# A change to a kernel

A Trainium2 kernel in raw Bass. Each change is traced through the code before it is run; then its result is given, and at the end why.

## The inputs

From the reference program:

~~~python
kernel_name = 'mk_early_fusion_d2_tok_img256_r4_02622d'
~~~

The reference program's inputs, by name, type and shape:

~~~text
x: float32 [8, 3, 64, 64]
txt: float32 [8, 77, 64]
L0_tok_ln1_g: float32 [192]
L0_tok_ln1_b: float32 [192]
L0_tok_W1: float32 [192, 64]
L0_tok_b1: float32 [64]
L0_tok_ln2_g: float32 [64]
L0_tok_ln2_b: float32 [64]
L0_tok_Wp1: float32 [64, 64]
L0_tok_bp1: float32 [64]
L0_tok_lnp_g: float32 [64]
L0_tok_lnp_b: float32 [64]
L0_tok_Wp2: float32 [64, 64]
L0_tok_bp2: float32 [64]
L0_attn_ln_g: float32 [64]
L0_attn_ln_b: float32 [64]
L0_attn_w_qkv: float32 [64, 768]
L0_attn_w_out: float32 [256, 64]
L0_attn_b_out: float32 [64]
L0_attn_res_kernel: float32 [8, 1, 33, 1]
L0_ffn_Wr: float32 [64, 8]
L0_ffn_br: float32 [8]
L0_ffn_ln_g: float32 [8, 64]
L0_ffn_ln_b: float32 [8, 64]
L0_ffn_W1: float32 [8, 64, 256]
L0_ffn_b1: float32 [8, 256]
L0_ffn_W2: float32 [8, 256, 64]
L0_ffn_b2: float32 [8, 64]
L1_attn_e: float32 [4, 512, 64]
L1_attn_p: float32 [512, 64]
L1_attn_ln_scale: float32 [64]
L1_attn_W_q: float32 [8, 64, 64]
L1_attn_W_k: float32 [8, 64, 64]
L1_attn_W_v: float32 [8, 64, 64]
L1_attn_W_o: float32 [64, 512]
L1_attn_gamma: float32 [1, 8, 1, 1]
L1_ffn_sW1: float32 [64, 64]
L1_ffn_sb1: float32 [64]
L1_ffn_sW2: float32 [64, 128]
L1_ffn_sb2: float32 [128]
L1_ffn_sW3: float32 [128, 64]
L1_ffn_sb3: float32 [64]
L1_ffn_eW1: float32 [4, 64, 128]
L1_ffn_eb1: float32 [4, 128]
L1_ffn_eW2: float32 [4, 128, 64]
L1_ffn_eb2: float32 [4, 64]
L1_ffn_eW3: float32 [4, 64, 64]
L1_ffn_eb3: float32 [4, 64]
L1_ffn_gW: float32 [64, 4]
L1_ffn_gb: float32 [4]
~~~

## The kernel

This version passes the check below. Parts that the changes do not touch are left out, as marked.

~~~python
from contextlib import ExitStack
import numpy as np
import concourse.bass as bass
from concourse import mybir
F32 = mybir.dt.float32
F32R = mybir.dt.float32r
ALU = mybir.AluOpType
ACT = mybir.ActivationFunctionType
AX = mybir.AxisListType
B = 8
D = 64
NI = 64
NX = 77
# ... lines 14 to 16 left out
PAD = -N % LM
GRP = (N + PAD) // LM
ZL = PAD // GRP
NL = LM - ZL + 1
U = NI + NX + 1
UT = U // 2
KP = 96
UL = U + KP
H = 8
DH = 32
SC = DH ** -0.5
# ... lines 28 to 30 left out
NP = 270
TT = 90
NT = 3
SW = NL + DH
ITERS = 6
EPS = 1e-5
# ... lines 37 to 41 left out
C_ID, C_CEN, C_AVG, C_AVP, C_D, C_NS, C_IOTA, C_EPS, C_EPS2, C_DV, C_KW, C_II, C_SEL = (
    0, 128, 192, 320, 448, 539, 571, 579, 580, 581, 582, 584, 648)
C_W = 648 + E0 // 2 * 128
def shape_constants():
# ... lines 46 to 48 left out
    c[:D, C_AVG:C_AVG + D] = 1.0 / D
    c[D:, C_AVG + D:C_AVG + 2 * D] = 1.0 / D
# ... lines 51 to 56 left out
    c[:, C_EPS] = EPS
    c[:, C_EPS2] = EPS * EPS
# ... lines 59 to 88 left out
def program(nc, xpatch, txt, w1, ln1, vec, mat, wide, const, out):
    with ExitStack() as ctx:
        def sb(name, shape, dt=F32):
            return ctx.enter_context(nc.sbuf_tensor(name, shape, dt))
        sems = {}
        def sem(name):
            if name not in sems:
                sems[name] = nc.alloc_semaphore(name=name)
            return sems[name]
# ... lines 98 to 101 left out
        PS = ctx.enter_context(nc.psum_tensor("PS", [128, 8, 512], F32))
        CO = sb("CO", [128, C_W])
        VE = sb("VE", [128, V_W])
        MA = sb("MA", [128, W_E1])
        WI = sb("WI", [128, X_W])
        W1A = sb("W1A", [128, D])
        W1B = sb("W1B", [D, D])
        G1A = sb("G1A", [128, 2])
        G1B = sb("G1B", [D, 2])
        ident = CO[:, C_ID:C_ID + 128]
        NG = sb("NG", [128, H + 2])
        FB1 = sb("FB1", [128, 2 * E0])
        WU = sb("WU", [1, 1])
        WH = sb("WH", [128, Y_W], F32R)
        WL = sb("WL", [128, Y_W], F32R)
        SEL = sb("SEL", [128, E0 // 2 * 128], F32R)
        RC = sb("RC", [NL, 1])
        RCK = sb("RCK", [NL, 1])
        HT = sb("HT", [KP, B, NP])
        first = ExitStack()
        def fs(name, shape, dt=F32):
            return first.enter_context(nc.sbuf_tensor(name, shape, dt))
        TAP = fs("TAP", [128, HALO + 1, D])
        HU = fs("HU", [KP, B, U])
        XL = fs("XL", [D, B, U])
        HX = fs("HX", [D, B, U])
        XAP = fs("XAP", [KP, B, UL])
        XC = fs("XC", [128, B, CW])
        AA = fs("AA", [KP, B, H, NL])
        CM = fs("CM", [NL, B, H])
        s_load = sem("loaded")
        def col(t, c, p=128, n=1):
            return t[0:p, c:c + n]
        def at(i, n, k):
            return i * n + (k + 1)
        def started(eng, names):
            for name in names:
                eng.sem_inc(sem(name), 1)
        def nxt(i, o, n, k):
            return i * n + (o * n + k + 1)
        FREE = {"d_cl": 4, "d_e": 3, "d_pv": 3, "d_res": 1}
        def atb(name, i, o, n, k):
            return i * (2 * n) + (o * n + k + 1 + FREE.get(name, 0))
        def batches(eng, body):
            with eng.Fori(0, B // 2 - 1) as i:
                body(i, 0, True)
                body(i, 1, True)
            body(B // 2 - 1, 0, True)
            body(B // 2 - 1, 1, False)
        def warm(function):
            nc.scalar.activation(WU[:, :], CO[0:1, 0:1], function)
        def need(eng, *waits):
# ... lines 154 to 160 stand in the diff
                last = nc.tensor.matmul(PS[o:o + D, c // 2, 0:width], CO[0:KP, C_CEN:C_CEN + D], src(c),
# ... lines 162 to 193 stand in the diff
            return S.enter_context(nc.sbuf_tensor(name, shape, dt))
        XA0 = ts("XA0", [128, 512])
        XA1 = ts("XA1", [D, 512])
        XC0 = ts("XC0", [128, 512])
        XC1 = ts("XC1", [D, 512])
        XQ0 = ts("XQ0", [128, 512])
        XQ1 = ts("XQ1", [D, 512])
        XS = ts("XS", [128, 512])
        TK = ts("TK", [KP, 512])
        TN = ts("TN", [D, 512])
        MB = ts("MB", [128, W_W - W_E1])
# ... lines 205 to 211 stand in the diff
        def half_tk(c):
            return TK[:, c * TS // 2:(c + 1) * TS // 2]
        FILL_HU, FILL_XC = 3, 4
        TAP_BANKS = (6, 7, 2)
        with nc.Block() as block:
            @block.sync
            def _(sp):
                sp.dma_start(XA0[:, :], xpatch[0:128, :]).then_inc(sem("patches"), 16)
                sp.dma_start(XA1[:, :], xpatch[128:PF, :]).then_inc(sem("patches"), 16)
                sp.dma_start(CO[:, 0:C_SEL], const[:, 0:C_SEL]).then_inc(sem("patches"), 16)
                sp.dma_start(G1A[:, :], ln1[0:128, :]).then_inc(s_load, 16)
                sp.dma_start(G1B[:, :], ln1[128:PF, :]).then_inc(s_load, 16)
                sp.dma_start(W1A[:, :], w1[0:128, :]).then_inc(s_load, 16)
                sp.dma_start(W1B[:, :], w1[128:PF, :]).then_inc(s_load, 16)
                sp.dma_start(VE[:, :], vec).then_inc(s_load, 16)
                sp.dma_start(CO[:, C_SEL:C_W], const[:, C_SEL:C_W]).then_inc(s_load, 16)
                sp.dma_start(HU[0:D, :, NI:NI + NX], txt.rearrange("f (b n) -> f b n", b=B)).then_inc(s_load, 16)
                sp.wait_ge(sem("seq_built"), 2)
                flat = XC[:, :, :].rearrange("p b w -> p (b w)")
                sp.dma_start(flat[D:128, 0:B * CW - 1], flat[0:D, 1:B * CW]).then_inc(sem("seq_shift"), 16)
                sp.wait_ge(sem("seq_shift"), 16)
            @block.scalar
            def _(act):
                act.wait_ge(sem("patches"), 48)
                act.dma_start(WI[:, :], wide).then_inc(sem("wides"), 16)
                act.dma_start(MA[:, :], mat[:, 0:W_E1]).then_inc(sem("mats"), 16)
                act.dma_start(MB[:, :], mat[:, W_E1:W_W]).then_inc(sem("more_mats"), 16)
                act.wait_ge(sem("p_cent"), 2)
                nc.scalar.activation(XQ0[:, :], XC0[:, :], ACT.Square)
                nc.scalar.activation(XQ1[:, :], XC1[:, :], ACT.Square).then_inc(sem("p_sq"), 1)
                act.wait_ge(sem("p_var"), 1)
                nc.scalar.activation(XS[:, :], PS[:, 1, :], ACT.Sqrt, bias=col(CO, C_EPS)).then_inc(sem("p_std"), 1)
                ln_act(act, "t2", 2, TS // 2, [False])
                ln_act(act, "tp", 2, TS // 2, [False])
                act.wait_ge(sem("tp_aff"), 1)
                nc.scalar.activation(TN[:, :], XA1[:, :], ACT.Silu).then_inc(sem("silu"), 1)
                ln_act(act, "a", 4, 2 * U, [False, True])
                act.wait_ge(sem("wvo_mm"), 1)
                nc.scalar.mul(WVO[:, :, :], PS[:, 5, :].rearrange("p (h o) -> p h o", h=H),
                              VE[:, V_LS:V_LS + 1]).then_inc(sem("wvo"), 1)
                for c in range(5):
                    act.wait_ge(sem("tap_mm"), c + 1)
                    k = 8 if c < 4 else 2
                    src = PS[:, TAP_BANKS[c % 3], 0:k * D].rearrange("p (j e o) -> p j e o", e=2, o=D)
                    nc.scalar.copy(TAP[0:D, 4 * c:4 * c + k // 2, :], src[0:D, :, 0, :])
                    nc.scalar.copy(TAP[D:128, 4 * c:4 * c + k // 2, :],
                                   src[D:128, :, 1, :]).then_inc(sem("tap_out"), 1)
                act.wait_ge(sem("pool_raw"), 2)
                nc.scalar.mul(XAP[0:D, :, U + 1:U + NL], XAP[0:D, :, U + 1:U + NL], 1.0 / GRP).then_inc(sem("pooled"), 1)
            @block.gpsimd
            def _(pool):
                for k, pad in enumerate((TK[D:KP, :], HU[D:KP, :, :], HU[0:D, :, U - 1:U], XC[:, :, :],
                                         XAP[D:KP, :, :], XAP[0:D, :, U - 1:U + 1], XAP[0:D, :, U + NL:UL],
                                         AA[D:KP, :, :, :], HT[0:D, :, N:NP], HT[D:KP, :, :],
# ... lines 266 to 269 left out
                for t in range(2):
                    wo = WI[:, X_WO + t * D:X_WO + (t + 1) * D].unsqueeze(1).broadcast_to([128, TAPS, D])
                    kd = WI[:, X_KD + t * TAPS:X_KD + (t + 1) * TAPS].unsqueeze(2).broadcast_to([128, TAPS, D])
# ... lines 273 to 275 left out
                pool.wait_ge(sem("more_mats"), 16)
                pool.wait_ge(s_load, 16 * 7)
                nc.gpsimd.tensor_copy(SEL[:, :], CO[:, C_SEL:C_SEL + E0 // 2 * 128])
                for o in range(0, 2 * E0, 4):
                    nc.gpsimd.tensor_tensor(MF[:, o * 128:(o + 4) * 128].rearrange("p (e n) -> p e n", e=2),
                                            MB[:, M_F1 + o * 128:M_F1 + (o + 4) * 128].rearrange("p (e n) -> p e n", e=2), VE[:, V_FG + o // 2:V_FG + o // 2 + 2].unsqueeze(2)
                                            .broadcast_to([128, 2, EH]), ALU.mult)
                nc.gpsimd.tensor_scalar(MB[:, M_Q:M_Q + 2 * H * D], MB[:, M_Q:M_Q + 2 * H * D],
                                        VE[:, V_LS:V_LS + 1], None, ALU.mult).then_inc(sem("wqk"), 1)
                for k, (y, w, n) in enumerate(((Y_S1, MA[:, W_S1:W_E1], Y_E1), (Y_E1, MB[:, 0:Y_F1 - Y_E1], Y_F1 - Y_E1),
                                               (Y_F1, MF[:, :], E0 * EH))):
                    pool.wait_ge(sem("wqk"), 1 + k)
                    nc.gpsimd.tensor_copy(WH[:, y:y + n], w).then_inc(sem("w_high"), 1)
                    pool.wait_ge(sem("w_high"), k + 1)
                    nc.gpsimd.tensor_tensor(WL[:, y:y + n], w, WH[:, y:y + n], ALU.subtract
                                            ).then_inc(sem("wqk"), 1)
                pool.wait_ge(sem("wvo"), 1)
                wvo = WVO[:, :, :].rearrange("p h o -> p (h o)")
                nc.gpsimd.tensor_copy(WH[:, Y_VO:Y_W], wvo).then_inc(sem("w_high"), 1)
                pool.wait_ge(sem("w_high"), 4)
                nc.gpsimd.tensor_tensor(WL[:, Y_VO:Y_W], wvo, WH[:, Y_VO:Y_W], ALU.subtract).then_inc(sem("wqk"), 1)
            @block.tensor
            def _(pe):
                pe.wait_ge(sem("patches"), 48)
                avp = CO[:, C_AVP:C_AVP + 128]
                nc.tensor.matmul(PS[:, 0, :], avp, XA0[:, :], start=True, stop=False)
                nc.tensor.matmul(PS[:, 0, :], avp[0:D, :], XA1[:, :], start=False, stop=True).then_inc(sem("p_mean"), 1)
                pe.wait_ge(sem("p_sq"), 1)
                nc.tensor.matmul(PS[:, 1, :], avp, XQ0[:, :], start=True, stop=False)
                nc.tensor.matmul(PS[:, 1, :], avp[0:D, :], XQ1[:, :], start=False, stop=True).then_inc(sem("p_var"), 1)
                pe.wait_ge(sem("p_aff"), 2)
                pe.wait_ge(s_load, 16 * 7)
                nc.tensor.matmul(PS[0:D, 2, :], W1A[:, :], XC0[:, :], start=True, stop=False)
                nc.tensor.matmul(PS[0:D, 2, :], W1B[:, :], XC1[:, :], start=False, stop=True).then_inc(sem("tok1"), 1)
                pe.wait_ge(sem("zeroed"), FILL_HU)
                ln_pe(pe, "t2", half_tk, (sem("tok1_b"), 1), 2, TS // 2)
                pe.wait_ge(sem("t2_aff"), 1)
                pe.wait_ge(sem("mats"), 16)
                nc.tensor.matmul(PS[0:D, 3, :], MA[0:D, W_P1:W_P1 + D], TN[:, :], start=True, stop=True).then_inc(sem("tok2"), 1)
# ... lines 315 to 322 stand in the diff
                        last = nc.tensor.matmul(PS[o * D:(o + 1) * D, 5, h * D:(h + 1) * D],
                                                MB[0:D, M_VT + h * D:M_VT + (h + 1) * D],
                                                MB[0:D, M_OT + h * D:M_OT + (h + 1) * D], start=True, stop=True)
                last.then_inc(sem("wvo_mm"), 1)
                pe.wait_ge(sem("wok"), 2)
                for c in range(5):
                    w = 512 if c < 4 else 2 * D
                    if c >= 3:
                        pe.wait_ge(sem("tap_out"), c - 2)
                    for t in range(2):
                        last = nc.tensor.matmul(PS[:, TAP_BANKS[c % 3], 0:w], WI[:, X_WVT + t * 128:X_WVT + (t + 1) * 128],
                                                WOK[:, t, c * 512:c * 512 + w], start=t == 0, stop=t == 1)
                    last.then_inc(sem("tap_mm"), 1)
                for j in range(2 * E0):
                    last = nc.tensor.matmul(PS[:, 3, j:j + 1], MB[0:D, M_F1 + j * 128:M_F1 + (j + 1) * 128],
                                            VE[0:D, V_FB + j // 2:V_FB + j // 2 + 1], start=True, stop=True)
                last.then_inc(sem("fb1_mm"), 1)
            @block.vector
            def _(dve):
                v = nc.vector
                dve.wait_ge(sem("p_mean"), 1)
                v.tensor_tensor(XC0[:, :], XA0[:, :], PS[:, 0, :], ALU.subtract).then_inc(sem("p_cent"), 1)
                v.tensor_tensor(XC1[:, :], XA1[:, :], PS[0:D, 0, :], ALU.subtract).then_inc(sem("p_cent"), 1)
                dve.wait_ge(sem("p_std"), 1)
                v.reciprocal(XQ0[:, :], XS[:, :]).then_inc(sem("p_rstd"), 1)
                dve.wait_ge(sem("p_rstd"), 1)
                v.tensor_tensor(XA0[:, :], XC0[:, :], XQ0[:, :], ALU.mult).then_inc(sem("p_norm"), 1)
                v.tensor_tensor(XA1[:, :], XC1[:, :], XQ0[0:D, :], ALU.mult).then_inc(sem("p_norm"), 1)
                dve.wait_ge(sem("p_norm"), 2)
                dve.wait_ge(s_load, 16 * 7)
                v.tensor_scalar(XC0[:, :], XA0[:, :], G1A[:, 0:1], G1A[:, 1:2], ALU.mult, ALU.add).then_inc(sem("p_aff"), 1)
                v.tensor_scalar(XC1[:, :], XA1[:, :], G1B[:, 0:1], G1B[:, 1:2], ALU.mult, ALU.add).then_inc(sem("p_aff"), 1)
                dve.wait_ge(sem("tok1"), 1)
                v.tensor_scalar(TK[0:D, :], PS[0:D, 2, :], VE[0:D, V_B1:V_B1 + 1], None, ALU.add).then_inc(sem("tok1_b"), 1)
                ln_dve(dve, "t2", 2, TS // 2, [lambda c: TN[:, c * TS // 2:(c + 1) * TS // 2]])
                dve.wait_ge(sem("t2_done"), 2)
                v.tensor_scalar(TN[:, :], TN[:, :], VE[0:D, V_G2:V_G2 + 1], VE[0:D, V_B2:V_B2 + 1], ALU.mult, ALU.add
                                ).then_inc(sem("t2_aff"), 1)
                dve.wait_ge(sem("tok2"), 1)
# ... lines 362 to 368 left out
                v.tensor_scalar(HU[0:D, :, 0:NI], PS[0:D, 4, :].rearrange("p (b n) -> p b n", b=B),
                                VE[0:D, V_BP2:V_BP2 + 1], None, ALU.add).then_inc(sem("stream"), 1)
                flat = lambda t, c: t[:, 2 * c:2 * c + 2, :].rearrange("p b n -> p (b n)")
                ln_dve(dve, "a", 4, 2 * U, [lambda c: flat(XL, c), lambda c: flat(HX, c)])
                dve.wait_ge(sem("a_done"), 8)
                v.tensor_scalar(XAP[0:D, :, 0:U - 1], HX[:, :, 0:U - 1], VE[0:D, V_GA:V_GA + 1], VE[0:D, V_BA:V_BA + 1],
# ... lines 375 to 377 left out
                v.tensor_copy(XC[0:D, :, HALO:HALO + COPIES * NI].rearrange("p b (r n) -> p b r n", r=COPIES),
                              XAP[0:D, :, 0:NI].unsqueeze(2).broadcast_to([D, B, COPIES, NI])).then_inc(sem("seq_built"), 1)
                v.tensor_copy(XC[0:D, :, HALO + COPIES * NI:HALO + N], XAP[0:D, :, NI:NI + NX]).then_inc(sem("seq_built"), 1)
                dve.wait_ge(sem("seq_built"), 2)
                first = GRP - PAD % GRP
                v.tensor_reduce(XAP[0:D, :, U + 1:U + 2], XC[0:D, :, HALO:HALO + first], AX.X, ALU.add
                                ).then_inc(sem("pool_raw"), 1)
                v.tensor_reduce(XAP[0:D, :, U + 2:U + NL],
                                XC[0:D, :, HALO + first:HALO + N].rearrange("p b (j t) -> p b j t", t=GRP),
                                AX.X, ALU.add).then_inc(sem("pool_raw"), 1)
                v.scalar_tensor_tensor(out=HX[:, :, :], in0=HU[0:D, :, :], scalar=VE[0:D, V_BO:V_BO + 1], in1=XL[:, :, :],
# ... lines 389 to 395 left out
        S = ExitStack()
# ... lines 397 to 403 left out
        E3 = ts("E3", [KP, H, U])
# ... lines 405 to 410 left out
        PT = ts("PT", [KP, 2, H, U])
# ... lines 412 to 416 left out
        OO = ts("OO", [128, 2, U])
# ... lines 418 to 420 left out
        def ss(name, shape):
            return short.enter_context(nc.sbuf_tensor(name, shape, F32))
# ... lines 423 to 428 left out
        with nc.Block() as block:
# ... lines 430 to 435 left out
            def _(pool):
                for k, pad in enumerate(pads):
# ... lines 438 to 440 left out
            def _(pe):
                def proj(i, o):
                    need(pe, ("n_qk", nxt(i, o, 1, 0)))
                    for j in range(4):
                        last = nc.tensor.matmul(PS[:, 0, j * KP:(j + 1) * KP],
                                                MA[0:KP, W_QKV + j * 128:W_QKV + (j + 1) * 128],
                                                XAP[:, bass.ds(i + o, 1), U:UL].rearrange("p a n -> p (a n)"),
# ... lines 448 to 464 left out
                with pe.Fori(0, B // 2) as i:
                    for o in range(2):
                        need(pe, ("n_a", i * 2 + (o + 2)), ("n_cm", at(i, 2, o)))
                        for q in range(2):
                            last = nc.tensor.matmul(PS[0:NL, 4 + 2 * o + q, 0:4 * NL], CO[0:KP, C_D:C_D + NL],
# ... lines 470 to 473 left out
            def _(act):
                warm(ACT.Exp)
                def copied(i, o):
                    need(act, ("n_proj", nxt(i, o, 1, 1)))
                    nc.scalar.copy(QL[:, :, :], PS[:, 0, 0:4 * KP].rearrange("p (j n) -> p j n", j=4)
                                   ).then_inc(sem("n_qk"), 1)
                def exps(i):
                    need(act, ("n_sub", at(i, 1, 1)), ("n_a", at(i, 1, 0)))
                    nc.scalar.activation(EE[:, :, :], DD[:, :, :], ACT.Exp, scale=SC).then_inc(sem("n_exp"), 1)
# ... lines 483 to 489 left out
            def _(dve):
                v = nc.vector
                score = PS[0:NL, 1:5, 0:2 * KP].rearrange("p r (k n) -> p r k n", k=2)[:, :, :, 0:NL]
                with dve.Fori(0, B) as i:
# ... lines 494 to 497 left out
                    v.tensor_tensor(DD[:, :, :].rearrange("p (k r) n -> p r k n", k=2), score,
                                    MX[:, :].rearrange("p (k r) -> p r k", k=2).unsqueeze(3).broadcast_to([NL, 4, 2, NL]),
# ... lines 500 to 506 left out
                    v.reciprocal(ZZ[:, 2, :], ZZ[:, 1, :]).then_inc(sem("n_z"), 1)
                    v.tensor_scalar(EE[:, :, 0], EE[:, :, 0], ROOT, None, ALU.mult).then_inc(sem("n_e0"), 1)
                    need(dve, ("n_z", at(i, 4, 3)))
                    v.tensor_scalar(ZZ[:, 3, :], ZZ[:, 2, :], CO[0:NL, C_DV:C_DV + 1], None, ALU.mult
                                    ).then_inc(sem("n_z"), 1)
                    need(dve, ("n_z", at(i, 4, 4)), ("n_e0", at(i, 1, 1)))
                    v.tensor_tensor(AA[0:NL, i, :, :], EE[:, :, :], ZZ[:, 3, :].unsqueeze(2).broadcast_to([NL, H, NL]),
# ... lines 514 to 527 left out
                v.reciprocal(RC[:, :], MX2[:, 0, 0:1]).then_inc(sem("n_rc"), 1)
# ... lines 529 to 536 left out
        SMALL = slice(NL, SW)
        with nc.Block() as block:
# ... lines 539 to 543 left out
            def _(pe):
                def front(i, o, k):
# ... lines 546 to 560 left out
                    elif k in (2, 3):
                        for u in (2 * k - 4, 2 * k - 3):
# ... lines 563 to 569 left out
                            nc.tensor.matmul(PS[0:KP, u % 3, 0:2 * U].rearrange("p (g n) -> p g n", g=2),
                                             QM[:, u // 2, U:UL], KM[:, u // 2, u % 2 * 2:u % 2 * 2 + 2, 0:U],
                                             start=True, stop=True).then_inc(sem("f_s3"), 1)
                    elif k in (4, 5):
                        for u in (2 * k - 8, 2 * k - 7):
# ... lines 575 to 578 left out
                            nc.tensor.matmul(PS[0:UT, (u + 1) % 3, 0:4 * KP].rearrange("p (g n) -> p g n", g=4),
                                             QM[:, u // 2, u % 2 * UT:(u % 2 + 1) * UT], KM[:, u // 2, :, U:UL],
                                             start=True, stop=True).then_inc(sem("f_s1"), 1)
                    elif k in (6, 7):
                        for u in (2 * k - 12, 2 * k - 11):
# ... lines 584 to 587 left out
                            for g in range(2):
                                for t in range(2):
                                    c = (2 * g + t) * KP
                                    last = nc.tensor.transpose(PS[0:UT, (u + 2) % 3, c:c + KP],
                                                               E3[:, 2 * u + g, t * UT:(t + 1) * UT], ident[0:KP, 0:KP])
# ... lines 593 to 600 left out
                    elif k in (10, 11):
                        for u in ((0, 1) if k == 10 else (2,)):
# ... lines 603 to 606 left out
                            for h in range(3 * u, min(3 * u + 3, H)):
                                for t in range(2):
                                    c = h % 3 * U + t * UT
                                    last = nc.tensor.transpose(PS[0:NL, (u + 1) % 3, c:c + KP], P1[:, 2 * h + t, :],
                                                               ident[0:KP, 0:KP])
# ... lines 612 to 625 left out
                def body(i, o, ahead):
# ... lines 627 to 654 left out
                    for h in range(H):
                        r, hh = h % 4, h // 4
                        last = nc.tensor.matmul(PS[32 * r:32 * r + 32, 6, hh * U:(hh + 1) * U], UU[:, h, :], PT[:, o, h, :],
# ... lines 658 to 660 left out
                    for t in range(2):
                        wo = WI[:, X_WO + t * D:X_WO + (t + 1) * D]
                        nc.tensor.matmul(PS[0:D, 3, 0:COPIES * NI], wo,
                                         OO[:, t, 0:NI].unsqueeze(1).broadcast_to([128, COPIES, NI]),
# ... lines 665 to 674 left out
            def _(act):
                def front(i, o, k):
                    a = o % 2
                    if k == 0:
                        need(act, ("f_pq", atb("f_pq", i, o, 1, 1)))
                        nc.scalar.copy(QM[:, :, :], PS[:, 0, 0:2 * UL].rearrange("p (j n) -> p j n", j=2)
                                       ).then_inc(sem("f_q"), 1)
                        need(act, ("f_pk", atb("f_pk", i, o, 1, 1)))
                        for r in (2, 3):
                            rows = slice(32 * r, 32 * r + 32)
                            last = nc.scalar.copy(KM[rows, :, r, :], PS[rows, 1, 0:2 * UL].rearrange("p (j n) -> p j n", j=2))
                        last.then_inc(sem("f_ka"), 1)
                    elif k in (2, 3):
                        for u in (2 * k - 4, 2 * k - 3):
                            need(act, ("f_nm3", atb("f_nm3", i, o, 4, u + 1)))
                            for g in range(2):
                                h = 2 * u + g
                                last = nc.scalar.activation(E3[0:NL, h, :], PS[0:NL, u % 3, g * U:(g + 1) * U], ACT.Exp,
                                                            scale=SC, bias=M3[:, h:h + 1], accum_out=Z3[:, 1, h:h + 1])
                            last.then_inc(sem("f_e3"), 1)
                    elif k in (6, 7):
                        if k == 6:
                            need(act, ("f_sub1", atb("f_sub1", i, o, 4, 4)))
                            nc.scalar.activation(E1_[:, :, :, :], E1_[:, :, :, :], ACT.Exp, scale=SC).then_inc(sem("f_e1"), 1)
                        for u in (2 * k - 12, 2 * k - 11):
                            need(act, ("f_t3", atb("f_t3", i, o, 4, u + 1)))
                            nc.scalar.copy(P3[0:UT, 2 * u:2 * u + 2, :, :].rearrange("p g t n -> p (g t n)"),
                                           PS[0:UT, (u + 2) % 3, 0:4 * KP]).then_inc(sem("f_p3"), 1)
                    elif k in (10, 11):
                        for u in ((0, 1) if k == 10 else (2,)):
                            need(act, ("f_t1", atb("f_t1", i, o, 3, u + 1)))
                            n = min(3, H - 3 * u)
                            nc.scalar.copy(PT[0:NL, a, 3 * u:3 * u + n, :].rearrange("p g n -> p (g n)"),
                                           PS[0:NL, (u + 1) % 3, 0:n * U]).then_inc(sem("f_pt"), 1)
                def body(i, o, ahead):
                    for q in range(2):
# ... lines 711 to 713 left out
                        nc.scalar.copy(ST[0:NL, 4 * q:4 * q + 4, SMALL], both[:, :, SMALL]).then_inc(sem("f_y0"), 1)
# ... lines 715 to 727 left out
                    nc.scalar.copy(OO[:, :, :], PS[:, 6, 0:2 * U].rearrange("p (t n) -> p t n", t=2)).then_inc(sem("f_oo"), 1)
# ... lines 729 to 733 left out
            def _(pool):
                def front(i, o, k):
# ... lines 736 to 742 left out
                    elif k == 8:
                        need(pool, ("f_z1", atb("f_z1", i, o, 3, 3)), ("f_e10", atb("f_e10", i, o, 1, 1)))
                        nc.gpsimd.tensor_tensor(P1[0:UT, :, :], E1_[:, :, :, :].rearrange("p h t n -> p (h t) n"),
                                                Z1[:, 2, :].unsqueeze(2).broadcast_to([UT, 2 * H, NL]),
# ... lines 747 to 766 left out
            def _(dve):
                v = nc.vector
                def front(i, o, k):
                    a = o % 2
                    if k == 0:
                        need(dve, ("f_pk", atb("f_pk", i, o, 1, 1)))
                        for r in (0, 1):
                            rows = slice(32 * r, 32 * r + 32)
                            last = v.tensor_copy(KM[rows, :, r, :], PS[rows, 1, 0:2 * UL].rearrange("p (j n) -> p j n", j=2))
                        last.then_inc(sem("f_kd"), 1)
                    elif k == 1:
                        need(dve, ("f_v", atb("f_v", i, o, 1, 1)))
                        v.tensor_tensor(VU[0:UT, :, :], PS[0:UT, 2, :].rearrange("p (t n) -> p t n", t=2),
                                        CO[0:UT, C_KW:C_KW + 2].unsqueeze(2).broadcast_to([UT, 2, H * DH]),
                                        ALU.mult).then_inc(sem("f_vu"), 1)
                    elif k in (2, 3):
                        for u in (2 * k - 4, 2 * k - 3):
                            s3 = PS[0:NL, u % 3, 0:2 * U].rearrange("p (g n) -> p g n", g=2)
# ... lines 785 to 789 left out
                    elif k in (4, 5):
                        for u in (2 * k - 8, 2 * k - 7):
# ... lines 792 to 795 left out
                            v.tensor_tensor(E1_[:, u // 2 * 4:u // 2 * 4 + 4, u % 2, :], s1,
                                            M1[:, u, :].unsqueeze(2).broadcast_to([UT, 4, NL]),
# ... lines 798 to 805 left out
                    elif k == 7:
                        e1 = E1_[:, :, :, :].rearrange("p h t n -> p (h t) n")
                        need(dve, ("f_z1", atb("f_z1", i, o, 3, 2)))
                        v.reciprocal(Z1[:, 2, :], Z1[:, 1, :]).then_inc(sem("f_z1"), 1)
# ... lines 810 to 812 left out
                    elif k == 8:
# ... lines 814 to 817 left out
                        v.scalar_tensor_tensor(out=Z3[:, 3, :], in0=E3[0:NL, :, U - 1], scalar=float(PAD - 1), in1=Z3[:, 2, :],
                                               op0=ALU.mult, op1=ALU.add).then_inc(sem("f_z3"), 1)
                    elif k == 9:
                        need(dve, ("f_z3", atb("f_z3", i, o, 4, 3)))
                        v.reciprocal(Z3[:, 0, :], Z3[:, 3, :]).then_inc(sem("f_z3"), 1)
                        need(dve, ("f_z3", atb("f_z3", i, o, 4, 4)))
                        v.tensor_scalar(Z3[:, 2, :], Z3[:, 0, :], CO[0:NL, C_DV:C_DV + 1], None, ALU.mult
                                        ).then_inc(sem("f_r3"), 1)
                        need(dve, ("f_w", atb("f_w", i, o, 1, 1)), ("f_r3", atb("f_r3", i, o, 1, 1)))
                        v.tensor_tensor(AS[0:NL, a, :, SMALL], PS[0:NL, 0, 0:H * DH].rearrange("p (g n) -> p g n", g=H),
                                        Z3[:, 2, :].unsqueeze(2).broadcast_to([NL, H, DH]), ALU.mult).then_inc(sem("f_w0"), 1)
                def body(i, o, ahead):
# ... lines 830 to 853 left out
                    v.tensor_tensor(flat(HT[0:D, b, 0:COPIES * NI]).rearrange("p (r n) -> p r n", r=COPIES),
                                    PS[0:D, 3, 0:COPIES * NI].rearrange("p (r n) -> p r n", r=COPIES),
                                    flat(HX[:, b, 0:NI]).unsqueeze(1).broadcast_to([D, COPIES, NI]), ALU.add
                                    ).then_inc(sem("f_hx"), 1)
                    v.tensor_tensor(flat(HT[0:D, b, COPIES * NI:N]), PS[0:D, 3, COPIES * NI:N], flat(HX[:, b, NI:NI + NX]),
                                    ALU.add).then_inc(sem("f_hx"), 1)
                    need(dve, ("f_hx", atb("f_hx", i, o, 2, 2)))
                    v.tensor_tensor(flat(HT[0:D, b, 0:N]), PS[D:128, 3, 0:N], flat(HT[0:D, b, 0:N]), ALU.add
# ... lines 862 to 868 left out
        first.close()
        XM = sb("XM", [128, B + 1, NP], F32R)
        XR = sb("XR", [D, B, NP])
        XN = sb("XN", [D, B, NP])
        WR = sb("WR", [TT, B * NT, E0])
        WT = sb("WT", [128, B, NP], F32R)
        def chunk(t, c, p=D):
            return t[0:p, :, :].rearrange("p b n -> p (b n)")[:, CH * c:CH * (c + 1)]
        def router_pe(pe, tag, weights, n, ready):
            pe.wait_ge(*ready)
# ... lines 879 to 882 left out
        def router_turn(pe, tag, n):
            pe.wait_ge(sem(tag + "_w"), 1)
            for k in range(B * NT):
                last = nc.tensor.transpose(PS[0:n, 1 + k // 5, k % 5 * TT:(k % 5 + 1) * TT], WR[:, k, 0:n],
                                           ident[0:TT, 0:TT])
            last.then_inc(sem(tag + "_turned"), 1)
        def router_act(act, tag, n, gates):
# ... lines 890 to 895 left out
            for q in range(5):
                w = min(5, B * NT - 5 * q) * TT
                nc.scalar.copy(WT[0:n, :, :].rearrange("p b n -> p (b n)")[:, 5 * TT * q:5 * TT * q + w],
                               PS[0:n, 1 + q, 0:w]).then_inc(sem(tag + "_wt"), 1)
        def router_dve(dve, tag, bias, n, gates):
            v = nc.vector
            K = B * NT
# ... lines 903 to 907 left out
            wide = lambda x: x.unsqueeze(2).broadcast_to([TT, K, n])
            iota = CO[0:TT, C_IOTA:C_IOTA + n].unsqueeze(1).broadcast_to([TT, K, n])
            L, D_, T, O1, O2 = (x[:, :, 0:n] for x in (RL, RD, RT, R1, R2))
            dve.wait_ge(sem(tag + "_logit"), 1)
            step(v.tensor_tensor(L, PS[0:TT, 7, 0:K * n].rearrange("p (k n) -> p k n", n=n),
                                 bias.unsqueeze(1).broadcast_to([TT, K, n]), ALU.add))
            step(v.tensor_reduce(RM[:, 0, :], L, AX.X, ALU.max))
            v.tensor_tensor(D_, L, wide(RM[:, 0, :]), ALU.subtract).then_inc(sem(tag + "_sub"), 1)
            top = RM[:, 0, :]
            for k, hot in enumerate((O1, O2)):
                step(v.tensor_tensor(T, L, wide(top), ALU.is_lt))
                step(v.scalar_tensor_tensor(out=T, in0=T, scalar=100.0, in1=iota, op0=ALU.mult, op1=ALU.add))
                step(v.tensor_reduce(RM[:, 1, :], T, AX.X, ALU.min))
                step(v.tensor_tensor(hot, iota, wide(RM[:, 1, :]), ALU.is_equal))
                if k == 0:
                    step(v.scalar_tensor_tensor(out=L, in0=hot, scalar=-1e30, in1=L, op0=ALU.mult, op1=ALU.add))
                    step(v.tensor_reduce(RM[:, 2, :], L, AX.X, ALU.max))
                    top = RM[:, 2, :]
            step(v.tensor_tensor(O1, O1, O2, ALU.add))
            dve.wait_ge(sem(tag + "_exp"), 1)
            if gates:
                step(v.tensor_reduce(RM[:, 1, :], RE[:, :, 0:n], AX.X, ALU.add))
                step(v.reciprocal(RM[:, 2, :], RM[:, 1, :]))
                step(v.tensor_tensor(T, RE[:, :, 0:n], wide(RM[:, 2, :]), ALU.mult))
                v.tensor_tensor(D_, T, wide(RM[:, 2, :]), ALU.subtract).then_inc(sem(tag + "_gsub"), 1)
                dve.wait_ge(sem(tag + "_gexp"), 1)
            step(v.tensor_tensor(T, RE[:, :, 0:n], O1, ALU.mult))
            step(v.tensor_reduce(RM[:, 1, :], T, AX.X, ALU.add))
            step(v.reciprocal(RM[:, 2, :], RM[:, 1, :]))
            v.tensor_tensor(WR[:, :, 0:n], T, wide(RM[:, 2, :]), ALU.mult).then_inc(sem(tag + "_w"), 1)
            for q in range(5):
                dve.wait_ge(sem(tag + "_wt"), q + 1)
                w = min(5, K - 5 * q) * TT
                part = WT[:, :, :].rearrange("p b n -> p (b n)")[:, 5 * TT * q:5 * TT * q + w]
                v.tensor_tensor(part[32:32 + n, :], PS[0:n, 1 + q, 0:w], part[0:n, :], ALU.subtract)
        def split_pool(pool, tag, src, done):
            for c in range(NCH):
                pool.wait_ge(sem(tag + "_done"), done(c))
                nc.gpsimd.tensor_copy(chunk(XM, c), chunk(src, c)).then_inc(sem(tag + "_high"), 1)
                pool.wait_ge(sem(tag + "_high"), c + 1)
                nc.gpsimd.tensor_tensor(XM[D:128, :, :].rearrange("p b n -> p (b n)")[:, CH * c:CH * (c + 1)],
                                        chunk(src, c), chunk(XM, c), ALU.subtract).then_inc(sem(tag + "_low"), 1)
                pool.wait_ge(sem(tag + "_low"), c + 1)
        RL, RD, RT, R1, R2, RE = (sb(n, [TT, B * NT, E0]) for n in ("RL", "RD", "RT", "R1", "R2", "RE"))
        RM = sb("RM", [TT, 3, B * NT])
# ... lines 953 to 963 stand in the diff
            def _(pool):
                nc.gpsimd.memset(WT[:, :, :].bitcast(F32), 0.0).then_inc(sem("clear"), 1)
                pool.wait_ge(sem("clear"), 1)
                nc.gpsimd.memset(XM[:, B, :].bitcast(F32), 0.0).then_inc(sem("clear"), 1)
                pool.wait_ge(sem("clear"), 2)
                split_pool(pool, "b", XN, lambda c: NCH + c + 1)
            @block.scalar
            def _(act):
                ln_act(act, "b", NCH, CH, [False, True])
                act.wait_ge(sem("clear"), 1)
                router_act(act, "r", E0, False)
            @block.vector
            def _(dve):
                ln_dve(dve, "b", NCH, CH, [lambda c: chunk(XR, c), lambda c: chunk(XN, c)])
                router_dve(dve, "r", WI[0:TT, X_BR:X_BR + E0], E0, False)
        phase_over()
        kept = ExitStack()
        YA = kept.enter_context(nc.sbuf_tensor("YA", [128, B, NP], F32))
        S = ExitStack()
        GE = ts("GE", [128, 2 * E0, NP])
        YW = ts("YW", [128, 4, NP])
        WB = ts("WB", [128, 2, NP])
        YS = ts("YS", [128, 2, NP])
        PAIRS = E0 // 2
        AHEAD = 4
        with nc.Block() as block:
            @block.sync
            def _(sp):
                started(sp, LOOP3)
                sp.sem_inc(sem("m_y"), PAIRS)
                sp.sem_inc(sem("m_started"), 1)
            def y_at(i, k):
                return at(i, PAIRS, k) + PAIRS
            @block.tensor
            def _(pe):
                def hidden(x, j):
                    nc.tensor.matmul(PS[:, j % AHEAD, 0:NP], WH[:, Y_F1 + j * 128:Y_F1 + (j + 1) * 128], x,
                                     start=True, stop=False)
                    nc.tensor.matmul(PS[:, j % AHEAD, 0:NP], WL[:, Y_F1 + j * 128:Y_F1 + (j + 1) * 128], x,
# ... lines 1003 to 1025 left out
            def _(act):
                warm(ACT.Gelu)
                with act.Fori(0, B) as i:
                    for j in range(2 * E0):
                        need(act, ("m_h", at(i, 2 * E0, j + 1)), ("m_y", y_at(i, j // 4 + 1 - PAIRS)))
                        nc.scalar.activation(GE[:, j, :], PS[:, j % AHEAD, 0:NP], ACT.Gelu, bias=FB1[:, j:j + 1]
# ... lines 1032 to 1054 left out
        S = ExitStack()
# ... lines 1056 to 1065 left out
        with nc.Block() as block:
            @block.tensor
            def _(pe):
                for c in range(NCH):
                    if c >= 2:
                        pe.wait_ge(sem("halves_in"), c - 1)
                    nc.tensor.matmul(PS[0:D, 6 + c % 2, 0:CH], CO[:, C_II:C_II + D], chunk(YA, c, 128),
                                     start=True, stop=True).then_inc(sem("halves"), 1)
                ln_pe(pe, "c", lambda c: chunk(HT, c, KP), (sem("halves_in"), NCH), NCH, CH)
            @block.gpsimd
            def _(pool):
                for k, (rows, value) in enumerate(((XK[:, :].bitcast(F32), 0.0), (KA[D:128, :, :, :], 0.25))):
# ... lines 1078 to 1080 left out
            def _(act):
                ln_act(act, "c", NCH, CH, [True])
                for c in range(NCH):
                    act.wait_ge(sem("c_done"), c + 1)
                    nc.scalar.copy(chunk(XM, c), chunk(XN, c)).then_inc(sem("c_high"), 1)
            @block.vector
            def _(dve):
                for c in range(NCH):
                    dve.wait_ge(sem("halves"), c + 1)
                    nc.vector.tensor_tensor(chunk(HT, c), PS[0:D, 6 + c % 2, 0:CH], chunk(HT, c), ALU.add
                                            ).then_inc(sem("halves_in"), 1)
                ln_dve(dve, "c", NCH, CH, [lambda c: chunk(XN, c)])
                for c in range(NCH):
                    dve.wait_ge(sem("c_high"), c + 1)
                    nc.vector.tensor_tensor(XM[D:128, :, :].rearrange("p b n -> p (b n)")[:, CH * c:CH * (c + 1)],
                                            chunk(XN, c), chunk(XM, c), ALU.subtract)
# ... lines 1097 to 1100 left out
        with nc.Block() as block:
# ... lines 1102 to 1123 left out
            def _(pe):
                def split_product(out_, y, m, x, swap=False):
                    for k, w in enumerate((WH, WL)):
# ... lines 1127 to 1129 left out
                def norms(i, o, p):
# ... lines 1131 to 1133 left out
                    for t in range(2):
                        c = NP + t * H + 2 * p
                        nc.tensor.matmul(PS[:, bank, c:c + 2], SQ[:, p, t * 128:(t + 1) * 128], CO[:, C_NS:C_NS + 2],
                                         start=True, stop=True)
                    for h in (2 * p, 2 * p + 1):
                        r, c = h % 4, NP + 2 * H + h // 4
                        last = nc.tensor.matmul(PS[32 * r:32 * r + 32, bank, c:c + 1],
                                                SQ[:, p, 256:288], CO[:, C_NS + h % 2:C_NS + h % 2 + 1],
                                                start=True, stop=True)
                    last.then_inc(sem("d_norm"), 1)
                def front(i, o, s):
                    if s < PAIRS:
# ... lines 1146 to 1153 left out
                        if s:
                            norms(i, o, s - 1)
# ... lines 1156 to 1158 left out
                    elif s == VT1:
                        need(pe, ("d_sq", atb("d_sq", i, o, PAIRS, PAIRS)))
                        split_product(PS[:, 6, :], Y_VO, H * D, XK[:, 128:256], True).then_inc(sem("d_v"), 1)
                        norms(i, o, PAIRS - 1)
# ... lines 1163 to 1204 left out
            def _(act):
                def front(i, o, s):
# ... lines 1207 to 1213 left out
                    for k in range(2):
                        half = PS[k * D:(k + 1) * D, 5, 0:NP]
                        last = nc.scalar.mul(QR[0:D, a, 2 * s + k, :], half, -2.0)
                    last.then_inc(sem("d_qa"), 1)
                def exps(i, o, u):
                    need(act, ("d_cl", atb("d_cl", i, o, 2 * UN, 2 * u + 2)), ("d_pv", atb("d_pv", i, o, UN, u - 2)))
                    if u < H:
                        nc.scalar.activation(EX[:, u % 3, :, :], CL[:, u % 3, :, :], ACT.Exp,
                                             scale=NG[:, u:u + 1]).then_inc(sem("d_e"), 1)
                    else:
                        nc.scalar.activation(EX[:, u % 3, 0, :], CL[:, u % 3, 0, :], ACT.Exp, scale=NG[:, H:H + 1])
                        nc.scalar.activation(EX[:, u % 3, 1, :], CL[:, u % 3, 1, :], ACT.Exp,
                                             scale=NG[:, H + 1:H + 2]).then_inc(sem("d_e"), 1)
# ... lines 1227 to 1240 left out
            def _(dve):
# ... lines 1242 to 1271 left out
                def body(i, o, ahead):
# ... lines 1273 to 1280 left out
                    mine = HT[0:D, bass.ds(i * 2 + o, 1), 0:N].rearrange("p a n -> p (a n)")
# ... lines 1282 to 1293 left out
        with nc.Block() as block:
            @block.tensor
            def _(pe):
                ln_pe(pe, "d", lambda c: chunk(HT, c, KP), (s_load, 16), NCH, CH)
                router_pe(pe, "g", MA[0:D, W_G:W_G + E1], E1, (sem("d_done"), NCH))
# ... lines 1299 to 1303 left out
            def _(act):
                ln_act(act, "d", NCH, CH, [False])
                router_act(act, "g", E1, True)
            @block.vector
            def _(dve):
                ln_dve(dve, "d", NCH, CH, [lambda c: chunk(XR, c)])
                router_dve(dve, "g", WI[0:TT, X_GB:X_GB + E1], E1, True)
        phase_over()
        S = ExitStack()
# ... lines 1313 to 1321 left out
        with nc.Block() as block:
# ... lines 1323 to 1334 left out
            def _(pool):
                for k, pad in enumerate((S1[D:KP, :], HF[D:KP, :])):
                    nc.gpsimd.memset(pad, 0.0).then_inc(sem("g_pad"), 1)
                    pool.wait_ge(sem("g_pad"), k + 1)
                with pool.Fori(0, B) as i:
                    need(pool, ("g_fin", at(i, 1, 0)))
                    nc.gpsimd.tensor_tensor(HF[0:D, :], HT[0:D, i, :], WI[0:D, X_SB3:X_SB3 + 1].broadcast_to([D, NP]),
# ... lines 1342 to 1345 left out
            def _(pe):
                def first_layer(i, o):
                    x = XM[:, bass.ds(i + o, 1), :].rearrange("p a n -> p (a n)")
                    need(pe, ("g_h1", nxt(i, o, 4, 0)))
                    for bank, y, m in ((0, Y_E1, 128), (1, Y_E1 + 128, 128), (2, Y_E1 + 256, 128),
# ... lines 1351 to 1353 left out
                        for k, w in enumerate((WH, WL)):
# ... lines 1355 to 1377 left out
                def output(i, ahead):
# ... lines 1379 to 1381 left out
                    for t in range(NT):
                        tok = slice(t * TT, (t + 1) * TT)
                        fin = PS[0:TT, 3, t * D:(t + 1) * D]
                        nc.tensor.matmul(fin, GA[:, tok], CO[:, C_II:C_II + D], start=True, stop=False)
                        nc.tensor.matmul(fin, S2[:, tok], WI[:, X_S3:X_S3 + D], start=False, stop=False)
                        last = nc.tensor.matmul(fin, HF[:, tok], ident[0:KP, 0:D], start=False, stop=True)
# ... lines 1388 to 1400 left out
            def _(act):
                def layers(i, o):
                    need(act, ("g_l1", nxt(i, o, 5, 1)), ("g_l2", nxt(i, o, 3, 0)))
                    nc.scalar.activation(H1[:, 0, :], PS[:, 0, 0:NP], ACT.Relu, bias=WI[:, X_EB1:X_EB1 + 1]
                                         ).then_inc(sem("g_h1"), 1)
                    need(act, ("g_l1", nxt(i, o, 5, 3)))
                    nc.scalar.activation(H1[:, 2, :], PS[:, 2, 0:NP], ACT.Relu, bias=WI[:, X_EB1 + 2:X_EB1 + 3]
                                         ).then_inc(sem("g_h1"), 1)
                    need(act, ("g_l1", nxt(i, o, 5, 5)))
                    nc.scalar.activation(S1[0:D, :], PS[0:D, 4, 0:NP], ACT.Relu, bias=VE[0:D, V_SB1:V_SB1 + 1]
                                         ).then_inc(sem("g_s1"), 1)
                def layers2(i, o):
                    need(act, ("g_l2", nxt(i, o, 3, 2)), ("g_l3", nxt(i, o, 2, 0)))
                    nc.scalar.activation(H2[:, 0, :], PS[:, 5, 0:NP], ACT.Relu, bias=WI[:, X_EB2:X_EB2 + 1]
                                         ).then_inc(sem("g_h2"), 1)
                    need(act, ("g_l2", nxt(i, o, 3, 1)), ("g_fin", nxt(i, o, 1, 0)))
                    nc.scalar.activation(S2[:, :], PS[:, 4, 0:NP], ACT.Relu, bias=WI[:, X_SB2:X_SB2 + 1]
                                         ).then_inc(sem("g_s2"), 1)
                def gates(i):
                    for q in range(2):
                        need(act, ("g_gate", at(i, 2, q + 1)), ("g_yg", at(i, 2, 0)))
                        nc.scalar.copy(GB[:, q, :], PS[:, 7, 0:NP]).then_inc(sem("g_gb"), 1)
# ... lines 1423 to 1463 left out
def kernel(**inputs):
# ... lines 1465 to 1482 left out
    rows = lambda r: np.broadcast_to(r[None, :], (128, r.shape[0]))
# ... lines 1484 to 1507 left out
~~~

## The check

Each version is built for the chip and then run in the instruction-level simulator with its race detector on. The run must end, and the outputs must be finite and agree with the reference within bounds. A version can fail by a data race, a semaphore race, a deadlock, NaN or inf, wrong values, a read of memory that it has not written, or a refusal by the build. The simulator fills memory that was never written with NaN and refuses most reads of bytes that still belong to an earlier tile.

## Change 1, to the kernel above

~~~diff
--- before.py
+++ after.py
@@ -154,7 +154,13 @@
             for name, value in waits:
                 eng.wait_ge(sem(name), value)
             eng.wait_ge(s_load, 16)
-        def ln_pe(pe, tag, src, ready, chunks, width):
+        def groups(width):
+            n = -(-width // 128)
+            size = -(-width // n)
+            return size, [min(g * size, width - size) for g in range(n)]
+        def ln_pe(pe, tag, src, ready, chunks, width, norms=1):
+            size, firsts = groups(width)
+            pairs, G = chunks // 2, len(firsts)
             pe.wait_ge(*ready)
             for c in range(chunks):
                 o = c % 2 * D
@@ -162,32 +168,61 @@
                                         start=True, stop=True)
                 if c % 2:
                     last.then_inc(sem(tag + "_centred"), 1)
-            for p in range(chunks // 2):
+            for p in range(pairs):
                 pe.wait_ge(sem(tag + "_squared"), p + 1)
-                nc.tensor.matmul(PS[:, 4 + p, 0:width], CO[:, C_AVG:C_AVG + 128], LSQ[:, p, 0:width],
-                                 start=True, stop=True).then_inc(sem(tag + "_var"), 1)
+                for g, first in enumerate(firsts):
+                    k = 2 * (p * G + g)
+                    last = nc.tensor.matmul(PS[0:size, 4, k:k + 2], LSQ[:, p, first:first + size],
+                                            CO[:, C_AVG:C_AVG + 2 * D:D], start=True, stop=True)
+            last.then_inc(sem(tag + "_var"), 1)
+            for n in range(norms):
+                for p in range(pairs):
+                    pe.wait_ge(sem(tag + "_widened"), n * pairs + p + 1)
+                    if n:
+                        pe.wait_ge(sem(tag + "_done"), 2 * ((n - 1) * pairs + p + 1))
+                    for g, first in enumerate(firsts):
+                        k = 2 * (p * G + g)
+                        last = nc.tensor.matmul(
+                            PS[:, 4 + p, first:first + size],
+                            LSW[0:size, n, k:k + 2, :].rearrange("p a d -> p (a d)"),
+                            ident[0:size, 0:size], start=True, stop=True)
+                    last.then_inc(sem(tag + "_spread"), 1)
         def ln_act(act, tag, chunks, width, twice):
+            size, firsts = groups(width)
+            K = chunks * len(firsts)
             for p in range(chunks // 2):
                 act.wait_ge(sem(tag + "_centred"), p + 1)
                 nc.scalar.activation(LSQ[:, p, 0:width], PS[:, p, 0:width],
                                      ACT.Square).then_inc(sem(tag + "_squared"), 1)
-            for p in range(chunks // 2):
-                act.wait_ge(sem(tag + "_var"), p + 1)
-                for n, t in enumerate(twice):
-                    nc.scalar.activation(LST[:, p, n, 0:width], PS[:, 4 + p, 0:width],
-                                         ACT.Sqrt, scale=1.0 + EPS if t else 1.0,
-                                         bias=col(CO, C_EPS2 if t else C_EPS)).then_inc(sem(tag + "_rooted"), 1)
+            act.wait_ge(sem(tag + "_var"), 1)
+            for n, t in enumerate(twice):
+                nc.scalar.activation(LST[0:size, n, 0:K], PS[0:size, 4, 0:K],
+                                     ACT.Sqrt, scale=1.0 + EPS if t else 1.0,
+                                     bias=col(CO, C_EPS2 if t else C_EPS, size)).then_inc(sem(tag + "_rooted"), 1)
+            act.wait_ge(sem(tag + "_inv"), 1)
+            for n in range(len(twice)):
+                for p in range(chunks // 2):
+                    k = slice(2 * p * len(firsts), 2 * (p + 1) * len(firsts))
+                    m = 2 * len(firsts)
+                    nc.scalar.copy(LSW[0:size, n, k, :], LST[0:size, n, k].unsqueeze(2).broadcast_to([size, m, D])
+                                   ).then_inc(sem(tag + "_widened"), 1)
         def ln_dve(dve, tag, chunks, width, outs):
-            k = len(outs)
+            size, firsts = groups(width)
+            pairs, k = chunks // 2, len(outs)
+            for p in range(pairs):
+                dve.wait_ge(sem(tag + "_squared"), p + 1)
+                nc.vector.tensor_copy(LCE[:, p, 0:width], PS[:, p, 0:width]).then_inc(sem(tag + "_kept"), 1)
+            dve.wait_ge(sem(tag + "_rooted"), k)
+            roots = LST[0:size, 0:k, 0:chunks * len(firsts)]
+            nc.vector.reciprocal(roots, roots).then_inc(sem(tag + "_inv"), 1)
             for n, dst in enumerate(outs):
-                for p in range(chunks // 2):
-                    dve.wait_ge(sem(tag + "_rooted"), p * k + n + 1)
-                    nc.vector.reciprocal(LST[:, p, n, 0:width],
-                                         LST[:, p, n, 0:width]).then_inc(sem(tag + "_inv"), 1)
-                    dve.wait_ge(sem(tag + "_inv"), n * (chunks // 2) + p + 1)
+                for p in range(pairs):
+                    dve.wait_ge(sem(tag + "_spread"), n * pairs + p + 1)
+                    if n == 0:
+                        dve.wait_ge(sem(tag + "_kept"), p + 1)
                     for o in range(2):
                         half = slice(o * D, (o + 1) * D)
-                        nc.vector.tensor_tensor(dst(2 * p + o), PS[half, p, 0:width], LST[half, p, n, 0:width],
+                        nc.vector.tensor_tensor(dst(2 * p + o), LCE[half, p, 0:width], PS[half, 4 + p, 0:width],
                                                 ALU.mult).then_inc(sem(tag + "_done"), 1)
         S = ExitStack()
         def ts(name, shape, dt=F32):
@@ -205,7 +240,9 @@
         MF = ts("MF", [128, E0 * EH])
         WVO = ts("WVO", [128, H, D])
         LSQ = ts("LSQ", [128, 2, 2 * U])
-        LST = ts("LST", [128, 2, 2, 2 * U])
+        LST = ts("LST", [128, 2, 12])
+        LSW = ts("LSW", [128, 2, 12, D])
+        LCE = ts("LCE", [128, 2, 2 * U])
         WOK = ts("WOK", [128, 2, (TAPS + 1) * D])
         TS = B * NI
         assert TS == 512
@@ -315,8 +352,8 @@
                 ln_pe(pe, "tp", half_tk, (sem("tok2_b"), 1), 2, TS // 2)
                 pe.wait_ge(sem("silu"), 1)
                 nc.tensor.matmul(PS[0:D, 4, :], MA[0:D, W_P2:W_P2 + D], TN[:, :], start=True, stop=True).then_inc(sem("tok3"), 1)
-                ln_pe(pe, "a", lambda c: HU[:, 2 * c:2 * c + 2, :].rearrange("p b n -> p (b n)"), (sem("stream"), 1), 4, 2 * U)
-                pe.wait_ge(sem("a_rooted"), 4)
+                ln_pe(pe, "a", lambda c: HU[:, 2 * c:2 * c + 2, :].rearrange("p b n -> p (b n)"), (sem("stream"), 1), 4, 2 * U, norms=2)
+                pe.wait_ge(sem("a_done"), 8)
                 pe.wait_ge(sem("more_mats"), 16)
                 for h in range(H):
                     for o in range(2):
@@ -953,11 +990,13 @@
         CH = 360
         NCH = B * NP // CH
         LSQ = sb("LSQb", [128, NCH // 2, CH])
-        LST = sb("LSTb", [128, NCH // 2, 2, CH])
+        LST = sb("LSTb", [128, 2, 18])
+        LSW = sb("LSWb", [128, 2, 18, D])
+        LCE = sb("LCEb", [128, NCH // 2, CH])
         with nc.Block() as block:
             @block.tensor
             def _(pe):
-                ln_pe(pe, "b", lambda c: chunk(HT, c, KP), (s_load, 16), NCH, CH)
+                ln_pe(pe, "b", lambda c: chunk(HT, c, KP), (s_load, 16), NCH, CH, norms=2)
                 router_pe(pe, "r", MA[0:D, W_R:W_R + E0], E0, (sem("b_done"), NCH))
                 router_turn(pe, "r", E0)
             @block.gpsimd
~~~

### Trace

1. The diff by hunk.
- `groups(width)` is new and splits a width into equal runs of at most 128 columns.
- `ln_pe`: the variance is now token-by-partition in `PS[0:size, 4, k:k+2]`. A second loop spreads `LSW` through `ident` into banks `4 + p`. New semaphores are `_widened` and `_spread`; `_var` is incremented once.
- `ln_act`: one Sqrt per norm into the small `LST`, then copies into `LSW`.
- `ln_dve`: copies centred data to `LCE` (`_kept`), does one reciprocal, then multiplies `LCE` by PSUM.
- First-phase buffers: `LST` shrinks; `LSW` and `LCE` are added.
- Tag "a" gets `norms=2`, and the wait before the WVO matmuls becomes `a_done` 8.
- Later-phase buffers `LSTb`, `LSWb`, `LCEb`; tag "b" gets `norms=2`.

2. Group arithmetic.
- Width 256 (t2, tp): n=2, size 128, firsts [0,128], K=2*2=4.
- Width 2U with U=64+77+1=142, so 284: n=3, size 95, firsts [0,95,189], K=4*3=12, which fills `LST [128, 2, 12]` exactly.
- Width 360: n=3, size 120, firsts [0,120,240]. NCH = 8*270/360 = 6, so K=18, matching `[128, 2, 18]`.
- At width 284, column 189 falls in two groups (95..189 and 189..283). Both compute the same token, and the second matmul has `start=True`, so it overwrites and does not add.

3. Is the variance right? The stationary operand is `LSQ[:, p, first:first + size]`, 128 rows by size columns; the moving one is `CO[:, C_AVG:C_AVG + 2 * D:D]`, columns 192 and 256. Column 192 holds 1/D in rows 0..63 and column 256 holds 1/D in rows 64..127. Output row t, column a is therefore the mean square of token first+t in half a. For "a", k runs 0,2,4 (p=0) and 6,8,10 (p=1); the last pair ends at 12.

Several `start=True` groups share bank 4. The Trainium skill's PSUM page states that such a matmul clears bits, not data, over the bank. Each group is one matmul, so nothing accumulates and earlier columns survive.

4. Is the spread right? `out[m, j] = sum_t LSW[t, m] * ident[t, j]`, with m = a*64+d, gives the reciprocal root of token j, half a, on partitions a*64..a*64+63. Columns first..first+size cover 0..width-1 for all three widths. M is 128, so all partitions DVE reads are written. The k index in the spread, 2*(p*G+g), is the one used by the variance, and the ACT slice `2*p*len(firsts)` to `2*(p+1)*len(firsts)` covers it: 0..5 and 6..11 for "a".

5. Can bank 4 be overwritten while ACT still reads the variance there? The first spread write waits `_widened` 1. That copy follows `act.wait_ge(sem(tag + "_inv"), 1)`, whose increment follows `_rooted` >= k on DVE, so every Sqrt has finished. The chain closes the question, also for two Sqrts in "a" and "b".

6. Is bank 4+p rewritten for n=1 before DVE has read n=0? PE waits `_done` >= 2*((n-1)*pairs+p+1): for "b", 2, 4, 6 at p=0,1,2. DVE increments twice per p in the same order. The values match. DVE reads bank 4 while PE fills bank 5, so there is no bank conflict.

7. Circular waits, tag "b" (pairs=3, k=2).
- PE emits centred, waits squared 1..3, then var 1.
- ACT squares, waits var 1, roots twice, waits inv 1, then emits six widened without further waits.
- DVE waits squared 1..3 for its copies, then rooted 2, then inv.
- PE waits widened 1..3, then 4..6 with done 2, 4, 6; DVE waits spread 1..6.

Every wait is met by something earlier. With one norm, PE emits only `pairs` spreads, and DVE with one output waits for only those. Calls with two outputs, "a" and "b", both have `norms=2`; "c", "d", "t2" and "tp" show one output.

8. `LCE`: are its reads ordered? DVE copies bank p after `_squared`, which follows both centred halves, so the bank is written and ACT's read is finished. The first multiply waits `_kept` p+1; for n=1 that value was already seen. Re-use by tp follows t2, where DVE waits `t2_done` 2. In "a", the copies wait for `a_squared`, which descends from `stream`, later on DVE than the tp multiplies.

9. Re-use of `LSW`, `LST` and `LSQ` across calls. PE's `t2` read of `LSW` ends before `t2_spread`, then t2_done, t2_aff, tok2 and tp work. ACT's next Sqrt waits `tp_var`, behind that chain. `LSQ` is rewritten by ACT only after it waited the previous `_var`.

10. Removed waits and nearby banks.
- DVE's old `_inv` wait before multiplying is replaced by ACT's wait on inv plus `_spread`.
- WVO writes bank 5, which "a" now uses for spread p=1. `a_done` 8 = 2 norms * 2 pairs * 2 halves covers all reads.
- tok3 uses bank 4 after `silu`, which follows tp. "a" starts after `stream` 1, the instruction reading that bank.
- For "c", spread p=2 uses bank 6, which `halves` also uses; `(sem("halves_in"), NCH)` shows those reads finished.
- Router logits use bank 7; `router_turn` uses banks 1..5 after `r_w`, which comes after all DVE multiplies.
- Router "r" waits `b_done` 6: the first norm writes XR in exactly the first six increments, unchanged.

11. Operand legality. The multiply takes `LCE` from SBUF and one tensor from PSUM, within VectorE's limit of one PSUM input. The moving operand with N=2 and step 64 stays in its row. Matmul operands are all fp32 and start at partition 0. ACT's broadcast copy has shapes [95, 6, 64] on both sides. `first` inside `ln_pe` is local to that function, so the outer `first` stack is untouched.

12. Space. First phase: 96+6144+2272 against 4544 bytes, +3968 per partition. Later: 144+9216+4320 against 8640, +5040. The total cannot be formed, since many buffers are left out. New semaphore names number 3 for each of 6 tags; the sites that might clash are left out.

13. Weighing. No ordering or index fault was found. The riskiest access is the spread into bank 4 over the variance, closed by the rooted, inv, widened chain; the next is its rewrite for norm 1, closed by the `_done` wait. What remains is the unseen space total and unseen names. The forecast is that the version passes.

Verdict before the run: it passes the check (chance of passing: 84 in 100).

### Result

The version passed the check.

## Why change 1 passed

A near version failed with a data race:

~~~text
PsumBankConflict: PSUM bank conflict (core 0): Activation READ(PS) and the earlier DVE READ(PS) both use PSUM bank 0, partitions 0-31, and nothing orders them: the earlier instruction is DVE instruction #9 and engine Activation is only synchronized with DVE instructions through #8.
Prior Instruction I-304 : DVE TensorCopy wait:S[t2_centred]>=1 out=[dt.float32@LCE_set:[[568, 128], [1, 256]]] in=[dt.float32@PS_set:[[4096, 128], [1, 256]]]  update:S[t2_kept]++1
Current Instruction I-77 : ACT Activation wait:S[t2_centred]>=1 out=[dt.float32@LSQ_set:[[568, 128], [1, 256]]] in=[dt.float32@PS_set:[[4096, 128], [1, 256]], 0, 1, 0] func=ActivationFunctionType.Square  update:S[t2_squared]++1
~~~

From that version to this one:

~~~diff
--- before.py
+++ after.py
@@ -211,5 +211,5 @@
             pairs, k = chunks // 2, len(outs)
             for p in range(pairs):
-                dve.wait_ge(sem(tag + "_centred"), p + 1)
+                dve.wait_ge(sem(tag + "_squared"), p + 1)
                 nc.vector.tensor_copy(LCE[:, p, 0:width], PS[:, p, 0:width]).then_inc(sem(tag + "_kept"), 1)
             dve.wait_ge(sem(tag + "_rooted"), k)
~~~

The easiest place to break was the read of the centred data in PSUM banks `p`. ACT squares `PS[:, p, 0:width]` into `LSQ`, and DVE now copies the same bytes into `LCE`. Both only read, yet the message treats two reads by different engines of one bank and the same partitions as a conflict when nothing orders them. The Trainium skill's PSUM page says the same of the chip: ScalarE-read against VectorE-read on one bank and quadrant raises `PSUM_COLLISION`.

In the near version DVE's copy waited for `_centred`, the semaphore that ACT's Square also waits for, so both could start together. The message shows exactly this pair: `DVE TensorCopy wait:S[t2_centred]>=1` and `ACT Activation wait:S[t2_centred]>=1`, both on bank 0.

In the passing version `dve.wait_ge(sem(tag + "_squared"), p + 1)` holds the copy until the Square of bank `p` has completed, because the increment sits on that Square. The multiplies then read `LCE` and `PS[half, 4 + p, 0:width]`, so DVE does not return to the centred banks. ACT's Sqrt on bank 4 is kept from the spread by `_rooted`, `_inv` and `_widened`, and DVE reads that bank only after `_spread`.

The trace in hindsight. The forecast was right. Step 8 decided it: "DVE copies bank p after `_squared`", so "ACT's read is finished", which is the order the near version lacked. Step 13 ranks the spread into bank 4 as riskiest; the near run shows that the bank-0 read pair was the place that broke.

Step 12 says "New semaphore names number 3 for each of 6 tags", and that count stands. The printed calls use six tags: t2, tp, a, b, c and d; the three names are `_kept`, `_widened`, `_spread`. 

Step 12 left the space total and possible name clashes open because of left-out lines; the result settles both for build and simulator.

To carry over. When a second engine starts to read a PSUM bank and quadrant that another engine also reads, check that a completion semaphore orders the two reads; a shared wait on the producer does not.
